# A change to a kernel

A Trainium2 kernel in raw Bass. Each change is traced through the code before it is run; then its result is given, and at the end why.

## The inputs

From the reference program:

~~~python
kernel_name = 'mk_gnn_resnorm_d1_gnn_r8_2b60a8'
~~~

The reference program's inputs, by name, type and shape:

~~~text
x: float32 [1250, 512]
src: int32 [40000]
dst: int32 [40000]
edge_attr_3: float32 [40000, 3]
edge_weight: float32 [40000]
L0_gnn_W1: float32 [128, 128]
L0_gnn_b1: float32 [128]
L0_gnn_W2: float32 [20, 384]
L0_gnn_b2: float32 [384]
L0_gnn_W3: float32 [128, 384]
L0_gnn_b3: float32 [384]
L0_gnn_U: float32 [128, 128]
L0_gnn_V: float32 [128, 128]
L0_gnn_Wu1: float32 [256, 128]
L0_gnn_bu1: float32 [128]
L0_gnn_Wu2: float32 [128, 384]
L0_gnn_bu2: float32 [384]
~~~

## The kernel

This version passes the check below. Parts that the changes do not touch are left out, as marked.

~~~python
from contextlib import ExitStack
import concourse.bass as bass
from concourse import mybir
import numpy as np
F32 = mybir.dt.float32
BF16 = mybir.dt.bfloat16
I32 = mybir.dt.int32
U16 = mybir.dt.uint16
F16 = mybir.dt.float16
ALU = mybir.AluOpType
ACT = mybir.ActivationFunctionType
AX = mybir.AxisListType
P = 128
R_CUT = 1.4415
N_RBF = 20
# ... lines 16 to 18 left out
TJ = 4
GE = TJ * P
SPAN = 32
GROUP = 6
WIDE = 8
SLOT_PAIRS = 8
STAGES = 4
KEY_STEP = 4096
QUAD = 4
PIECE_PAIRS = 20
CELL = 84
WINDOW = 64
STACK_BUFS = 4
# ... lines 32 to 36 left out
TABLES = 6
WORK_TABLES = 4
def build(nc, x, src, dst, ea, ew, W1, b1, W2, b2, W3, b3, U, V, Wu1, bu1, Wu2, bu2, out):
    N, D = x.shape
    E = src.shape[0]
    C = W1.shape[0]
    C3 = 3 * C
    TW = C3 + 2 * C
    NW = -(-N // P)
    NFULL = N // P
    NTAIL = N - NFULL * P
    NT = -(-E // P)
    NGF = E // GE
# ... lines 50 to 55 stand in the diff
    QUADS = -(-PAIRS // 2)
    PIECES = -(-PAIRS // PIECE_PAIRS)
    PIECE_TILES = 2 * PIECE_PAIRS
    PIECE_QUADS = PIECE_TILES // QUAD
    GP = GROUP // 2
    NG = -(-PAIRS // GP)
    LG = PAIRS // GP
    NCOL = GR * TJ
    LAST_BASE = N
# ... lines 65 to 70 stand in the diff
    SUM_ROWS = P * ZB * 256 // C
    THIRD = -(-NPAD // 3)
    SUMMED_BY = [-(-((w + 1) * P * E // N + MARGIN) // (GROUP * P)) for w in range(EARLY_BLOCKS)]
    FIRST_SLOT = [GP * n + 8 + (GP * n) % 2 for n in SUMMED_BY]
    assert all(b - a >= 14 for a, b in zip(FIRST_SLOT, FIRST_SLOT[1:])) and FIRST_SLOT[-1] + 14 < PAIRS
    assert NG * GROUP <= NCOL and 4 * (LAST_BASE + SPAN) <= SUM_ROWS and 4 * NPAD <= SUM_ROWS and TCOL % 2 == 0
# ... lines 77 to 80 left out
    with ExitStack() as ctx:
        def sb(name, shape, dt=F32):
            return ctx.enter_context(nc.sbuf_tensor(name, shape, dt))
        def sem(name):
            return ctx.enter_context(nc.semaphore(name))
        psum = ctx.enter_context(nc.psum_tensor("psum", [P, 8, 512], F32))
        bank = [psum[:, i, :] for i in range(8)]
# ... lines 88 to 90 left out
            def cut(self, width, dt=F32, rows=P):
                words = width if dt in (F32, I32) else -(-width // 2)
                a = self.ap[0:rows, self.at:self.at + words]
                self.at += words
                assert self.at <= self.width
                if dt in (BF16, F16, U16):
                    return a.bitcast(dt)[:, 0:width]
                return a if dt == F32 else a.bitcast(dt)
        scratch = sb("scratch", [P, SCRATCH])
        work = sb("work", [P, NW * D + 2 * TJ * TW])
# ... lines 101 to 103 left out
        ident = sb("ident", [P, P])
# ... lines 105 to 110 left out
        zeros_bf = sb("zeros_bf", [P, 512], BF16)
        w1 = sb("w1", [P, C])
        w3 = sb("w3", [P, C3])
        u_uv = sb("u_uv", [P, 2, C])
# ... lines 115 to 121 left out
        harmonic = sb("harmonic", [P, N_RBF])
        half_pi = sb("half_pi", [P, 1])
        least_square = sb("least_square", [P, 1])
        r_c = sb("r_c", [P, NCOL])
        coef_c = sb("coef_c", [P, NCOL])
        xw = sb("xw", [P, NW, D])
        dst_c = sb("dst_c", [P, NCOL])
        src_c = sb("src_c", [P, NCOL], I32)
        sh_c = sb("sh_c", [P, NCOL])
        slow_c = sb("slow_c", [P, NCOL], F16)
        rel_c = sb("rel_c", [P, NCOL])
# ... lines 133 to 136 left out
        step_b = sb("step_b", [P, NG])
        next_base = sb("next_base", [P, 1])
        lane_diff = sb("lane_diff", [P, SPAN], F16)
# ... lines 140 to 143 left out
        r_rad, r_work, r_side = regions()
# ... lines 145 to 149 left out
        bias_less = r_rad.cut(2 * C3, rows=3)
        ones_row = r_rad.cut(P, rows=1)
        level = r_rad.cut(6)
        node_no_i = r_rad.cut(P, I32)
        key_no_i = r_rad.cut(KEYS, I32)
        lane_i = r_rad.cut(1, I32)
# ... lines 156 to 163 stand in the diff
        widest = r_rad.cut(1, rows=1)
        row_i = r_rad.cut(1, I32)
        row_f = r_rad.cut(1)
        least = r_rad.cut(TJ, rows=GR)
        most = r_rad.cut(TJ, rows=GR)
        uT = r_rad.cut(C)
        harmonic_i = r_rad.cut(N_RBF, I32)
        STARTS = r_rad.at
        src_i = r_work.cut(GE, I32, rows=GR)
        dst_i = r_work.cut(GE, I32, rows=GR)
# ... lines 174 to 176 left out
        src_f = r_work.cut(GE, rows=GR)
        dst_f = r_work.cut(GE, rows=GR)
        dst_hi_f = r_work.cut(GE, rows=GR)
        cut_c = r_work.cut(NCOL)
        r_work.cut(NW * D + 2 * TJ * TW - WORK_TABLES * TW - r_work.at)
        x_in = xw
# ... lines 183 to 189 stand in the diff
        x1T, x1_new, h1T = ([r_work.cut(n)] for n in (D, D, C))
        covered = x1T[0][:, 0:NCOL]
        r_work.cut(NW * D + 2 * TJ * TW - 2 * 2 * TW - r_work.at)
        rows = [r.cut(2 * TW).rearrange("p (j f) -> p j f", j=2) for r in (r_work,) * 2 + (r_side,) * (SLOT_PAIRS - 2)]
# ... lines 194 to 202 left out
        shift = r_rad.cut(NG * SPAN).rearrange("p (n m) -> p n m", n=NG)
# ... lines 204 to 206 left out
        r_rad, r_work, r_side = regions()
# ... lines 208 to 211 left out
        many_f = r_rad.cut(1, rows=1)
        many = r_rad.cut(1, I32, rows=1)
        r_work.cut(NW * D + 2 * TJ * TW - 2 * 2 * TW)
        y = r_work.cut(2 * D).rearrange("p (b f) -> p b f", b=2)
# ... lines 216 to 231 stand in the diff
        sums_in = [sem(f"sums_in{b}") for b in range(2)]
# ... lines 233 to 239 stand in the diff
        LATE_BANKS = (4, 5, 7, 0)
        EARLY = len(EARLY_BANKS)
        def out_bank(d):
            return EARLY_BANKS[d] if d < EARLY else LATE_BANKS[d - EARLY]
        def block_bank(w):
            return bank[7] if w < EARLY_BLOCKS else bank[4 + w - EARLY_BLOCKS]
# ... lines 246 to 255 left out
        def through(n, b, of=2):
            return (n + of - 1 - b) // of
# ... lines 258 to 284 left out
        def _(sp):
# ... lines 286 to 292 left out
            sp.wait_ge(S["edge_pads"], 1)
            load_rows(r_r, ew, 1, S["ld_r"])
            sp.wait_ge(S["edge_pads"], 5)
            for a, b_, width in ((dst_i, dst, 1), (dst_hi_i, dst, 1), (src_i, src, 1)):
                load_rows(a, b_, width, S["ld_edges"])
            load_rows(ea_r, ea.rearrange("e k -> (e k)"), 3, S["ld_attr"])
            sp.wait_ge(S["w2_clear"], 1)
            for lo in (0, WINDOW):
                sp.dma_start(wb[lo:lo + 3 * N_RBF, :], W2.unsqueeze(0).to_broadcast((3, N_RBF, C3))).then_inc(S["ld_w2"], 16)
            sp.dma_start(wb[WINDOW + 3 * N_RBF:WINDOW + 3 * N_RBF + 3, :], on_rows(b2, 3)).then_inc(S["ld_w2"], 16)
            sp.dma_start(bias_f[:, C3:2 * C3], on_rows(bu2, 3)).then_inc(S["ld_w2"], 16)
# ... lines 304 to 309 stand in the diff
            sp.wait_ge(S["tables_made"], 5)
            sp.wait_ge(S["sums_zeroed"], 16)
            def nodes_of(n):
                sp.reg_load(at_reg, base_i[0:1, n:n + 1])
                at = sp.snap(at_reg, min_val=0, max_val=LAST_BASE)
                return sum_nodes[bass.ds(at, SPAN), :, :]
# ... lines 316 to 342 left out
            with more_passes(sp):
                with sp.Fori(0, EXTRA) as r:
# ... lines 345 to 354 left out
                    sp.wait_ge(L["hot_made"], 2 * LG)
                    sp.wait_ge(L["counted"], LG)
                    sp.wait_ge(L["summed"], PAIRS)
# ... lines 358 to 363 stand in the diff
                    sp.wait_ge(L["combined"], LG)
                    sp.wait_ge(L["sums_taken"], LG)
                    sp.wait_ge(L["counts_taken"], LG)
                    sp.wait_ge(L["table_step"], TABLE_STEPS)
                    into = nodes_of(0)
                    sp.dma_start(total[0:SPAN, :], into.rearrange("n k c -> n (k c)")).then_inc(L["start_in"], 16)
# ... lines 370 to 401 left out
        def _(pool):
            g = nc.gpsimd
            g.memset(r_r, 1.0).then_inc(S["edge_pads"], 1)
            g.memset(x_in[:, NFULL, :], 0.0).then_inc(S["x_pads"], 1)
            g.memset(wb, 0.0).then_inc(S["w2_clear"], 1)
            g.memset(dst_i, -1).then_inc(S["edge_pads"], 1)
            g.memset(dst_hi_i, 2 * NPAD).then_inc(S["edge_pads"], 1)
            g.memset(src_i, 0).then_inc(S["edge_pads"], 1)
            g.memset(ea_r, 0.0).then_inc(S["edge_pads"], 1)
            g.iota(row_i, pattern=[[0, 1]], base=0, channel_multiplier=1).then_inc(S["bias_step"], 1)
            g.memset(ident[:, :], 0.0).then_inc(S["pool_const"], 1)
# ... lines 413 to 418 stand in the diff
            g.tensor_scalar(level[0:3, 0:1], row_f[0:3, :], 1.0, None, ALU.is_ge).then_inc(S["bias_step"], 1)
            g.tensor_scalar(level[0:3, 1:2], row_f[0:3, :], 2.0, None, ALU.is_ge).then_inc(S["bias_step"], 1)
            pool.wait_ge(S["bias_step"], 4)
            def split_bias(lo, hi, at):
                f, high_, less = bias_f[:, lo:hi], bias_high[:, lo:hi], bias_less[:, lo:hi]
                for k in range(2):
                    g.tensor_copy(high_, f).then_inc(S["bias_step"], 1)
                    pool.wait_ge(S["bias_step"], at + 3 * k + 1)
                    g.tensor_scalar(less, high_, level[0:3, k:k + 1], None, ALU.mult).then_inc(S["bias_step"], 1)
# ... lines 428 to 430 left out
                g.tensor_copy(bias_parts[:, lo:hi], f).then_inc(S["bias_made"], 1)
            pool.wait_ge(S["ld_b3"], 16)
            split_bias(0, C3, 4)
            g.iota(lane_i, pattern=[[0, 1]], base=0, channel_multiplier=1).then_inc(S["pool_const"], 1)
# ... lines 435 to 441 stand in the diff
                ins.then_inc(S["pool_step"], 1)
                pool.wait_ge(S["pool_step"], pool_steps[0])
            from_ = [0] + SUMMED_BY + [NG]
# ... lines 445 to 454 stand in the diff
            then(g.tensor_copy(lane, lane_i))
            then(g.tensor_scalar(lane_k, lane, -(SPAN - 1) / 2, 1.0 / SPAN, ALU.add, ALU.mult))
            then(g.tensor_scalar(lane_k, lane_k, MAGIC, MAGIC, ALU.add, ALU.subtract))
            then(g.tensor_scalar(lane_k, lane_k, -float(SPAN), None, ALU.mult))
            then(g.tensor_tensor(lane, lane, lane_k, ALU.add))
            then(g.tensor_scalar(lane_diff[:, :], node_no[:, 0:SPAN], lane, -1.0, ALU.subtract, ALU.mult))
            g.tensor_scalar(stack[:, :], lane_diff[:, :], 0.0, None, ALU.is_equal).then_inc(S["pool_const"], 1)
            g.tensor_copy(node_wide, node_no[:, :].unsqueeze(2).to_broadcast((P, P, WIDE))).then_inc(S["pool_const"], 1)
# ... lines 463 to 469 left out
            for k in range(2):
                g.tensor_copy(wb_high, wb).then_inc(S["w2_step"], 1)
                pool.wait_ge(S["w2_step"], 3 * k + 1)
                g.tensor_scalar(wb_less, wb_high, level[:, 2 + k:3 + k], None, ALU.mult).then_inc(S["w2_step"], 1)
                pool.wait_ge(S["w2_step"], 3 * k + 2)
                g.tensor_tensor(wb, wb, wb_less, ALU.subtract).then_inc(S["w2_step"], 1)
                pool.wait_ge(S["w2_step"], 3 * k + 3)
            g.tensor_copy(w2s[:, :], wb).then_inc(S["w2_made"], 1)
            split_bias(C3, 2 * C3, 10)
            def gather(i):
                if i >= SLOT_PAIRS:
                    pool.wait_ge(L["summed"], i - SLOT_PAIRS + 1)
                for j in range(2):
                    g.indirect_dma_start(
# ... lines 484 to 490 stand in the diff
                gather(i)
            with more_passes(pool), pool.Fori(0, EXTRA) as r:
# ... lines 493 to 495 left out
            def split(w):
                pool.wait_ge(S["update_hi"], w + 1)
                g.tensor_tensor(x1[:, w, :], x1[:, w, :], update_parts[:, w, 0, :], ALU.subtract).then_inc(S["update_less_hi"], 1)
                pool.wait_ge(S["update_mid"], w + 1)
                g.tensor_tensor(update_parts[:, w, 2, :], x1[:, w, :], update_parts[:, w, 1, :], ALU.subtract
                                ).then_inc(S["update_split"], 1)
# ... lines 502 to 504 left out
        def _(act):
            a = nc.scalar
            def load_x(lo, hi, done):
                a.dma_start(x_in[:, 0:NFULL, lo:hi], x[0:NFULL * P, lo:hi].rearrange("(w p) f -> p w f", p=P)).then_inc(done, 16)
                a.dma_start(x_in[0:NTAIL, NFULL, lo:hi], x[NFULL * P:N, lo:hi]).then_inc(done, 16)
            act.wait_ge(S["x_pads"], 1)
# ... lines 511 to 517 stand in the diff
                a.activation(hT[:, lo:hi], bank[5 + c][:, 0:hi - lo], ACT.Silu, bias=b1c[:, :]).then_inc(S["h_made"], 1)
            def take_attr(c):
                act.wait_ge(S["edges_turned"], 3 + c)
                a.copy(ea_c[:, c].rearrange("p (g j) -> p j g", j=TJ),
                       bank[(2, 3, 4)[c]][:, 0:NCOL].rearrange("p (j g) -> p j g", j=TJ)).then_inc(S["attr_taken"], 1)
            def take_filter(w):
                b = w % TABLES
                act.wait_ge(S["filter_made"], w + 1)
                if w >= TABLES:
                    act.wait_ge(table_stored[b], 16 * (w // TABLES))
                a.copy(table_out[b][:, C3:TW], filter_bank(w)[:, C:C3]).then_inc(S["table_rest_made"], 1)
            def store_table(w):
                act.wait_ge(S["table_vec_made"], w + 1)
                act.wait_ge(S["table_rest_made"], w + 1)
                a.dma_start(node_table[w * P:(w + 1) * P, :], table_out[w % TABLES]).then_inc(table_stored[w % TABLES], 16)
            def sine(p):
                act.wait_ge(L["turn_made"], p + 1)
                a.activation(piece_cells(p, 1), piece_cells(p, 1), ACT.Sin, scale=TWO_PI).then_inc(L["sin_made"], 1)
            def copy_wave(p):
                act.wait_ge(L["wave_made"], p + 1)
                if p >= 2:
                    act.wait_ge(L["stack_turned"], PIECE_QUADS * (p - 1))
                a.copy(piece_cells(p, 3), piece_cells(p, 1)).then_inc(L["wave_copied"], 1)
            def take_stack(q):
                act.wait_ge(L["stack_turned"], q + 1)
                if q >= STACK_BUFS:
                    act.wait_ge(L["basis_made"], 2 * (q - STACK_BUFS) + 2)
                a.copy(stacks[:, q % STACK_BUFS].rearrange("p t e -> p (t e)"), bank[7]).then_inc(L["stack_taken"], 1)
            words, spans = NW * TCOL // 2, 5
            def zero_counts(k):
                act.wait_ge(S["edges_turned"], 5)
                act.wait_ge(S["span_made"], 2)
# ... lines 550 to 556 stand in the diff
            a.copy(src_f, src_i).then_inc(S["edges_float"], 1)
            a.copy(dst_f, dst_i).then_inc(S["edges_float"], 1)
            for w in range(1, 3):
                take_filter(w)
                store_table(w - 1)
            for c in range(3):
                take_attr(c)
            for w in range(3, NW):
                take_filter(w)
                store_table(w - 1)
                if 4 <= w < 4 + spans:
                    zero_counts(w - 4)
            store_table(NW - 1)
            sine(0)
            copy_wave(0)
# ... lines 572 to 578 stand in the diff
            def key_offsets(i):
                b = i % 2
# ... lines 581 to 708 left out
        def _(dve):
            v = nc.vector
            steps = [0]
            def then(ins):
                steps[0] += 1
                ins.then_inc(S["dve_step"], 1)
                dve.wait_ge(S["dve_step"], steps[0])
# ... lines 716 to 720 left out
            v.memset(ones_row, 1.0).then_inc(S["dve_const"], 1)
            v.memset(ones_col[:, :], 1.0).then_inc(S["dve_const"], 1)
            v.memset(cells[:, :, :, 4 * N_RBF:CELL], 1.0).then_inc(S["cells_set"], 1)
            def columns(ap):
                return ap.rearrange("p (g j) -> p j g", j=TJ)
            def turned(i, rows_=P):
                return bank[i][0:rows_, 0:NCOL].rearrange("p (j g) -> p j g", j=TJ)
            def by_group(ap):
                return ap[:, 0:NG * GROUP].rearrange("p (n i) -> p n i", i=GROUP)
            dve.wait_ge(S["r_turned"], 1)
# ... lines 731 to 742 stand in the diff
                v.tensor_tensor(table_out[b][:, 0:C3].rearrange("p (k c) -> p k c", k=3),
# ... lines 744 to 750 stand in the diff
                if p >= 2:
                    dve.wait_ge(L["stack_turned"], PIECE_QUADS * (p - 1))
                    dve.wait_ge(L["wave_copied"], p - 1)
                v.tensor_tensor(piece_cells(p, 1), per_edge(r_c, p),
                                harmonic[:, :].unsqueeze(1).to_broadcast((P, PIECE_TILES, N_RBF)), ALU.mult
                                ).then_inc(L["angle_made"], 1)
            def near(p):
                dve.wait_ge(L["angle_made"], p + 1)
                v.tensor_scalar(piece_cells(p, 2), piece_cells(p, 1), MAGIC, MAGIC, ALU.add, ALU.subtract
                                ).then_inc(L["turn_near"], 1)
            def remainder(p):
                dve.wait_ge(L["turn_near"], p + 1)
                v.tensor_tensor(piece_cells(p, 1), piece_cells(p, 1), piece_cells(p, 2), ALU.subtract
                                ).then_inc(L["turn_made"], 1)
            def scaled(p):
                dve.wait_ge(L["sin_made"], p + 1)
                v.tensor_tensor(piece_cells(p, 1), piece_cells(p, 1), per_edge(coef_c, p), ALU.mult
                                ).then_inc(L["wave_made"], 1)
            def less_high(p):
                dve.wait_ge(L["wave_made"], p + 1)
                v.tensor_tensor(piece_cells(p, 2), piece_cells(p, 1), high_half(p, 1), ALU.subtract
                                ).then_inc(L["less_high_made"], 1)
            def low_part(p):
# ... lines 774 to 806 stand in the diff
                into = lower[1][:, 0:NG] if 2 * far < NG else base_f
                then(v.tensor_tensor(into, lower[0][:, 0:NG], lower[0][:, far:far + NG], ALU.min))
                lower.reverse()
                far *= 2
            v.tensor_copy(base_f[:, LG:NG], base_f[:, LG - 1:LG].to_broadcast((1, NG - LG))).then_inc(S["base_made"], 1)
            table_vec(5)
            dve.wait_ge(S["base_made"], 1)
            dve.wait_ge(S["need_set"], EARLY_BLOCKS + 1)
            v.tensor_tensor(top_f[:, NG:2 * NG], need_f, base_f, ALU.subtract).then_inc(S["dve_step"], 1)
            steps[0] += 1
# ... lines 817 to 837 stand in the diff
                v.tensor_tensor(step_b[:, 1:NG], base_b[:, 1:NG], base_b[:, 0:NG - 1], ALU.subtract).then_inc(step, 1)
                v.tensor_copy(base_i[:, :], base_b[0:1, :]).then_inc(step, 1)
# ... lines 840 to 853 stand in the diff
                t, b = tiles_of(n), n % 2
                T = t.stop - t.start
                if n >= 2:
                    dve.wait_ge(L["summed"], pairs_by(n - 2))
                v.tensor_tensor(hot[:, b, 0:T, 0, :], node_no[:, 0:SPAN].unsqueeze(1).to_broadcast((P, T, SPAN)),
                                rel_c[:, t].unsqueeze(2).to_broadcast((P, T, SPAN)), ALU.is_equal).then_inc(L["hot_made"], 1)
                dve.wait_ge(L["hot_made"], 2 * n + 1)
                v.tensor_tensor(hot[:, b, 0:T, 1:4, :], hot[:, b, 0:T, 0:1, :].to_broadcast((P, T, 3, SPAN)),
                                ea_c[:, :, t].rearrange("p k j -> p j k").unsqueeze(3).to_broadcast((P, T, 3, SPAN)),
                                ALU.mult).then_inc(L["hot_made"], 1)
# ... lines 864 to 870 left out
            def messages(i, rows_in):
# ... lines 872 to 880 left out
                vec = rows[s][:, :, 0:C3].rearrange("p j (k c) -> p j k c", k=3)
                v.tensor_tensor(vec, vec, psum[:, q, 0:C].unsqueeze(2).to_broadcast((P, 2, 3, C)), ALU.mult
                                ).then_inc(L["products_made"], 1)
            base_reg = dve.alloc_register("first_node_of_group")
            def add_counts(n):
# ... lines 886 to 891 stand in the diff
                v.tensor_tensor(into, into, bank[6][:, 0:KEYS].rearrange("p (s d) -> p s d", s=NW), ALU.add
                                ).then_inc(L["counts_taken"], 1)
# ... lines 894 to 912 left out
            def update(w):
# ... lines 914 to 918 left out
                v.tensor_tensor(x1[:, w, 0:C3].rearrange("p (c k) -> p c k", k=3),
                                kept(vu, w).rearrange("p (c k) -> p c k", k=3),
                                first.unsqueeze(2).to_broadcast((P, C, 3)), ALU.mult).then_inc(B["update_made"], 1)
                dve.wait_ge(B["dot_scaled"], w + 1)
                v.tensor_tensor(x1[:, w, C3:D], dot, third, ALU.add).then_inc(B["update_made"], 1)
            block_steps = [(new_x1, at_slots(0)), (products, at_slots(9)), (dots, at_slots(10)), (update, at_slots(13))]
            steps_at = [(angles, piece_slots(0)), (near, piece_slots(1)), (remainder, piece_slots(2)),
                        (scaled, piece_slots(3)), (less_high, piece_slots(4)), (low_part, piece_slots(5))]
            def message_pass(rows_in=None):
                if rows_in is not None:
# ... lines 929 to 941 stand in the diff
                        sender_hots(n)
                    if i % GP == 2 and n + 1 < LG:
                        receiver_hots(n + 1)
                    for step, slots in steps_at:
                        if i in slots:
                            step(slots[i])
                    if rows_in is None:
                        for step, slots in reversed(block_steps):
                            if i in slots:
# ... lines 951 to 960 stand in the diff
                dve.reg_mov(reg, 32 * through(PAIRS, s, SLOT_PAIRS))
            with more_passes(dve):
                with dve.Fori(0, EXTRA) as r:
# ... lines 964 to 968 left out
                    step = L["table_step"]
                    v.tensor_scalar(covered, rel_c[:, :], float(SPAN), None, ALU.is_lt).then_inc(step, 1)
# ... lines 971 to 991 left out
                v.tensor_copy(countsT[:, 0, w, :], counts[:, w, 0:NPAD]).then_inc(S["counts_split"], 1)
# ... lines 993 to 1007 left out
            v.tensor_scalar(many, many_f, 255.5, None, ALU.is_gt).then_inc(S["many_set"], 1)
# ... lines 1009 to 1024 left out
            for w in range(NW):
# ... lines 1026 to 1034 left out
                v.tensor_scalar(st[:, 8:9], st[:, 7:8], EPS, None, ALU.add).then_inc(S["var_made"], 1)
                dve.wait_ge(S["std_made"], w + 1)
                v.reciprocal(st[:, 10:11], st[:, 9:10]).then_inc(S["ln_scale"], 1)
                dve.wait_ge(S["ln_scale"], w + 1)
                v.tensor_scalar(xw[:, w, :], res, st[:, 6:7], st[:, 10:11], ALU.subtract, ALU.mult).then_inc(S["y_made"], 1)
        @block.tensor
# ... lines 1041 to 1046 stand in the diff
                last = turn_(bank[4][:, j * GR:(j + 1) * GR], r_r[:, j * P:(j + 1) * P], ident[0:GR, 0:GR])
            last.then_inc(S["r_turned"], 1)
            pe.wait_ge(S["ld_s"], 32)
            for c in range(3):
                for i in range(4 * c, min(NW, 4 * c + 4)):
                    last = turn_(bank[5 + c][:, (i % 4) * P:(i % 4 + 1) * P], x_in[:, i, C3:D], ident[:, :])
                last.then_inc(S["s_turned"], 1)
            pe.wait_ge(S["ld_table_weights"], 48)
            for c, (lo, hi) in enumerate(THIRDS):
                pe.wait_ge(S["s_taken"], c + 1)
                mm(bank[5 + c][:, 0:hi - lo], w1[:, :], sT[:, lo:hi], start=True, stop=True).then_inc(S["z_made"], 1)
            def filter_of(w):
                pe.wait_ge(S["h_made"], min(3, max(w, w // 4) + 1))
# ... lines 1060 to 1090 stand in the diff
            turn_(bank[2][:, 0:C], u_uv[:, 0, :], ident[:, :]).then_inc(S["uv_turned"], 1)
            pe.wait_ge(S["uv_taken"], 1)
            mm(bank[3][:, 0:C], uT, v_sb[:, :], start=True, stop=True).then_inc(S["uv_made"], 1)
# ... lines 1094 to 1097 left out
            def turn_stack(q, read_first=None):
                if q % PIECE_QUADS == 0:
                    pe.wait_ge(L["low_made"], q // PIECE_QUADS + 1)
# ... lines 1101 to 1107 left out
                for j in range(QUAD):
                    for h in range(2):
                        last = mm(bank[7][h * WINDOW:(h + 1) * WINDOW, j * P:(j + 1) * P], window(QUAD * q + j, h),
                                  ident_bf[:, :], start=True, stop=True)
                last.then_inc(L["stack_turned"], 1)
            def basis(i):
                pe.wait_ge(L["stack_taken"], i // 2 + 1)
                for j in range(2):
                    last = mm(bank[2 * (i % 2) + j][:, 0:C3], stacks[:, (i // 2) % STACK_BUFS, 2 * (i % 2) + j, :], w2s[:, :],
                              start=True, stop=True)
                last.then_inc(L["basis_made"], 1)
            def count(n, tiles):
# ... lines 1120 to 1124 left out
                for t in tiles:
                    last = mm(bank[6][:, 0:KEYS], src_hot[:, n % 2, :, t], key_hot[:, n % 2, t, :],
                              start=t == 0, stop=True, skip_group_check=True)
                if tiles.stop == 2 * pairs_by(n) - GROUP * n:
                    last.then_inc(L["counted"], 1)
# ... lines 1130 to 1135 stand in the diff
            def add_up(i):
                n, b, s = group_of(i), 4 + group_of(i) % 2, i % SLOT_PAIRS
                first, t = i == GP * n, 2 * (i - GP * n)
# ... lines 1139 to 1146 left out
                for k in range(3):
                    for j in range(2):
                        last = mm(bank[b][(2 + j) * SPAN:(3 + j) * SPAN, k * C:(k + 1) * C], hot[:, n % 2, t + j, 1 + k, :],
                                  rows[s][:, j, 4 * C:5 * C], start=first and k == 0, stop=True, skip_group_check=True)
                last.then_inc(L["summed"], 1)
            def combine(n):
                pe.wait_ge(L["copied"], n + 1)
                for k in range(4):
                    last = mm(bank[4 + n % 2][k * SPAN:(k + 1) * SPAN, 0:C], stack[:, :], total[:, k * C:(k + 1) * C],
                              start=True, stop=True, skip_group_check=True)
                last.then_inc(L["combined"], 1)
            def turn_x1(w):
                pe.wait_ge(B["x1_made"], 2 * w + 2)
                for i in range(4):
                    last = turn_(block_bank(w)[:, i * P:(i + 1) * P], kept(x1_new, w)[:, i * P:(i + 1) * P], ident[:, :])
                last.then_inc(B["x1T_turned"], 1)
            def vectors(w, h, done):
                for i in range(3):
                    last = mm(block_bank(w)[:, i * C:(i + 1) * C], kept(x1T, w)[:, i * C:(i + 1) * C], u_uv[:, h, :],
# ... lines 1166 to 1173 left out
            def turn_norms(w):
# ... lines 1175 to 1177 left out
                for k in range(3):
                    last = mm(block_bank(w)[:, 0:C], squares[:, k, :], ident[:, :], start=k == 0, stop=k == 2)
# ... lines 1180 to 1247 left out
            def degrees(w):
                pe.wait_ge(S["counts_split"], w + 1)
                for c in range(3):
                    n = min(THIRD, NPAD - c * THIRD)
                    last = mm(bank[6][0:1, 0:n], ones_col[:, :], countsT[:, 0, w, c * THIRD:c * THIRD + n],
# ... lines 1253 to 1255 left out
            def second_messages(d, s, r=0):
                n = P if s < NFULL else NTAIL
                for k in range(3):
                    last = mm(bank[out_bank(d)], countsT[0:n, r, s, d * P:(d + 1) * P], update_parts[0:n, s, k, :],
# ... lines 1260 to 1308 left out
~~~

## The check

Each version is built for the chip and then run in the instruction-level simulator with its race detector on. The run must end, and the outputs must be finite and agree with the reference within bounds. A version can fail by a data race, a semaphore race, a deadlock, NaN or inf, wrong values, a read of memory that it has not written, or a refusal by the build. The simulator fills memory that was never written with NaN and refuses most reads of bytes that still belong to an earlier tile.

## Change 1, to the kernel above

~~~diff
--- before.py
+++ after.py
@@ -50,6 +50,7 @@
     ETAIL = E - NGF * GE
     GR = 81
     NPAD = NW * P
+    V_PARTS = ((0, 3), (3, 6), (6, NFULL))
     THIRDS = ((0, 512), (512, 1024), (1024, NPAD))
     WINDOWS = ((0, 4), (4, 8), (8, NW))
     PAIRS = -(-NT // 2)
@@ -65,6 +66,8 @@
     TCOL = N + SPAN
     EXTRA = -(-N // SPAN)
     TABLE_STEPS = 10
+    SOON = 6
+    SHIFT_SLOT = 12
     FAR = 2.0 ** 20
     KEYS = NW * SPAN
     ZB = 21
@@ -156,8 +159,6 @@
         lane = r_rad.cut(1)
         lane_k = r_rad.cut(1)
         lower = [r_rad.cut(2 * NG, rows=1) for _ in range(2)]
-        lows = r_rad.cut(NCOL, rows=1)
-        highs = r_rad.cut(NCOL, rows=1)
         base_f = r_rad.cut(NG, rows=1)
         top_f = r_rad.cut(2 * NG, rows=1)
         need_f = r_rad.cut(NG, rows=1)
@@ -183,7 +184,6 @@
         sT = r_side.cut(NPAD)
         hT = r_side.cut(NPAD)
         table_out = [r.cut(TW) for r in (r_work,) * WORK_TABLES + (r_side,) * (TABLES - WORK_TABLES)]
-        src_col = rel_c[:, :]
         r_rad, r_work, r_side = regions()
         counts_flat = r_work.cut(NW * TCOL, U16)
         counts = counts_flat.rearrange("p (s d) -> p s d", s=NW)
@@ -216,16 +216,17 @@
         sums_again = r_work.cut(SUM_BUFS * D).rearrange("p (b f) -> p b f", b=SUM_BUFS)
         update_parts = r_side.cut(NW * 3 * D, BF16).rearrange("p (w k f) -> p w k f", w=NW, k=3)
         stat = r_side.cut(NW * 12).rearrange("p (w f) -> p w f", w=NW)
-        names = """ld_s ld_v ld_r ld_edges ld_attr ld_w2 ld_b3 ld_table_weights ld_uv ld_weights edge_pads x_pads w2_clear
-        cells_set pool_const pool_step dve_const half_pi_set dve_step r_turned r_taken cos_in cos_done w2_step
+        names = """ld_s ld_r ld_edges ld_attr ld_w2 ld_b3 ld_table_weights ld_uv ld_weights edge_pads x_pads w2_clear
+        cells_set harmonic_set pool_const pool_step dve_const half_pi_set dve_step r_turned r_taken cos_in cos_done w2_step
         w2_made bias_step bias_made edges_float edges_turned edges_taken attr_taken span_made span_turned
-        span_taken base_made base_spread base_taken ranges_set tables_made s_turned s_taken z_made h_made
+        base_made base_spread base_taken ranges_set tables_made s_turned s_taken z_made h_made
         filter_made table_vec_made table_rest_made uv_turned uv_taken uv_made uv_set sums_zeroed counts_zeroed
         carry_zeroed pass_done pass_seen pass_begun pass_go bases_read need_set again_ready again_seen again_begun again_go
-        residual_made counts_split degree_made many_set rest_made update_hi update_less_hi update_mid
+        lower_set residual_made counts_split degree_made many_set rest_made update_hi update_less_hi update_mid
         update_split window_done res_made ln_stats ln_mean var_made std_made ln_scale y_made y_stored""".split()
         S = {n: sem(n) for n in names}
         table_stored = [sem(f"table_stored{b}") for b in range(TABLES)]
+        ld_v = [sem(f"ld_v{k}") for k in range(len(V_PARTS))]
         block_names = """x1_made x1T_turned x1T_taken u_made u_taken v_made v_taken v_squared norm_turned norm_made gate_taken z1_made
         h1_made gate_made prod_made dot_made dot_scaled update_made""".split()
         B = {n: sem(n) for n in block_names}
@@ -233,7 +234,7 @@
         sums_back = [sem(f"sums_back{b}") for b in range(SUM_BUFS)]
         loop_names = """products_made basis_made src_hot_made key_off_made key_hot_made hot_made counted summed
         copied combined sums_taken counts_taken table_step stored start_in angle_made turn_near turn_made sin_made wave_made
-        wave_copied less_high_made low_made stack_turned stack_taken""".split()
+        wave_copied less_high_made low_made shift_made stack_turned stack_taken""".split()
         L = {n: sem(n) for n in loop_names}
         gathered = [sem(f"gathered{s}") for s in range(SLOT_PAIRS)]
         EARLY_BANKS = (7, 0, 1, 2, 3, 6)
@@ -304,6 +305,7 @@
             sp.dma_start(u_uv[:, 0, :], U).then_inc(S["ld_uv"], 16)
             sp.dma_start(v_sb[:, :], V).then_inc(S["ld_uv"], 16)
             sp.wait_ge(S["dve_const"], 2)
+            sp.wait_ge(S["table_vec_made"], NW - 2)
             sp.dma_start(sum_rows.rearrange("(p b r) c -> p b (r c)", p=P, b=ZB),
                          zeros_bf[:, :].bitcast(F32).unsqueeze(1).to_broadcast((P, ZB, 256))).then_inc(S["sums_zeroed"], 16)
             at_reg = sp.alloc_register("first_node")
@@ -358,6 +360,7 @@
                     for name in ("angle_made", "turn_near", "turn_made", "sin_made", "wave_made", "wave_copied", "less_high_made",
                                  "low_made"):
                         sp.wait_ge(L[name], PIECES)
+                    sp.wait_ge(L["shift_made"], 1)
                     sp.wait_ge(L["stack_turned"], QUADS)
                     sp.wait_ge(L["stack_taken"], QUADS)
                     sp.wait_ge(L["copied"], LG)
@@ -413,6 +416,11 @@
             pool.wait_ge(S["pool_const"], 1)
             g.affine_select(out=ident[:, :], in_=ident[:, :], compare_op=ALU.not_equal, fill=1.0, base=0,
                             pattern=[[-1, P]], channel_multiplier=1).then_inc(S["pool_const"], 1)
+            g.iota(harmonic_i, pattern=[[1, N_RBF]], base=1, channel_multiplier=0).then_inc(S["harmonic_set"], 1)
+            pool.wait_ge(S["harmonic_set"], 1)
+            g.tensor_copy(harmonic[:, :], harmonic_i).then_inc(S["harmonic_set"], 1)
+            pool.wait_ge(S["harmonic_set"], 2)
+            g.tensor_scalar(harmonic[:, :], harmonic[:, :], 1.0 / (2 * R_CUT), None, ALU.mult).then_inc(S["harmonic_set"], 1)
             pool.wait_ge(S["bias_step"], 1)
             g.tensor_copy(row_f, row_i).then_inc(S["bias_step"], 1)
             pool.wait_ge(S["bias_step"], 2)
@@ -435,7 +443,6 @@
             g.iota(key_no_i.rearrange("p (s d) -> p s d", s=NW), pattern=[[KEY_STEP, NW], [1, SPAN]], base=0,
                    channel_multiplier=0).then_inc(S["pool_const"], 1)
             g.iota(node_no_i, pattern=[[1, P]], base=0, channel_multiplier=0).then_inc(S["pool_const"], 1)
-            g.iota(harmonic_i, pattern=[[1, N_RBF]], base=1, channel_multiplier=0).then_inc(S["pool_const"], 1)
             g.memset(total[:, :], 0.0).then_inc(S["carry_zeroed"], 1)
             def then(ins):
                 pool_steps[0] += 1
@@ -445,10 +452,8 @@
             for w in range(EARLY_BLOCKS + 1):
                 g.memset(need_f[:, from_[w]:from_[w + 1]], float(w * P + SPAN - 1 if w else 0)).then_inc(S["need_set"], 1)
             pool_steps = [0]
-            pool.wait_ge(S["pool_const"], 6)
+            pool.wait_ge(S["pool_const"], 5)
             g.tensor_copy(ident_bf[:, :], ident[:, :]).then_inc(S["pool_const"], 1)
-            then(g.tensor_copy(harmonic[:, :], harmonic_i))
-            g.tensor_scalar(harmonic[:, :], harmonic[:, :], 1.0 / (2 * R_CUT), None, ALU.mult).then_inc(S["pool_const"], 1)
             then(g.tensor_copy(node_no[:, :], node_no_i))
             pool.sem_inc(S["pool_const"], 1)
             g.tensor_copy(key_no[:, :], key_no_i).then_inc(S["pool_const"], 1)
@@ -484,7 +489,7 @@
                         out=rows[i % SLOT_PAIRS][:, j, :], out_offset=None, in_=node_table,
                         in_offset=bass.IndirectOffsetOnAxis(ap=src_c[:, 2 * i + j:2 * i + j + 1], axis=0)
                     ).then_inc(gathered[i % SLOT_PAIRS], 16)
-            pool.wait_ge(S["edges_taken"], 3)
+            pool.wait_ge(S["edges_taken"], 2)
             for b in range(TABLES):
                 pool.wait_ge(table_stored[b], 16 * through(NW, b, TABLES))
             for i in range(PAIRS):
@@ -511,7 +516,15 @@
             load_x(C3, D, S["ld_s"])
             for to, from_ in ((w1[:, :], W1), (b1c[:, :], b1.rearrange("(p a) -> p a", a=1)), (w3[:, :], W3)):
                 a.dma_start(to, from_).then_inc(S["ld_table_weights"], 16)
-            load_x(0, C3, S["ld_v"])
+            for k, (lo, hi) in enumerate(V_PARTS):
+                a.dma_start(x_in[:, lo:hi, 0:C3], x[lo * P:hi * P, 0:C3].rearrange("(w p) f -> p w f", p=P)).then_inc(ld_v[k], 16)
+            a.dma_start(x_in[0:NTAIL, NFULL, 0:C3], x[NFULL * P:N, 0:C3]).then_inc(ld_v[-1], 16)
+            for c, (lo, hi) in enumerate(THIRDS):
+                act.wait_ge(S["s_turned"], c + 1)
+                a.copy(sT[:, lo:hi], bank[5 + c][:, 0:hi - lo]).then_inc(S["s_taken"], 1)
+            act.wait_ge(S["cos_in"], 1)
+            act.wait_ge(S["half_pi_set"], 1)
+            a.activation(cut_c, cut_c, ACT.Sin, bias=half_pi[:, :], scale=-float(np.pi / R_CUT)).then_inc(S["cos_done"], 1)
             for c, (lo, hi) in enumerate(THIRDS):
                 act.wait_ge(S["z_made"], c + 1)
                 act.wait_ge(S["ld_table_weights"], 48)
@@ -550,7 +563,31 @@
                 lo, hi = k * words // spans, (k + 1) * words // spans
                 a.copy(work[:, lo:hi], zeros_bf[:, 0:1].to_broadcast((P, hi - lo))).then_inc(S["counts_zeroed"], 1)
             take_filter(0)
-            act.wait_ge(S["cos_in"], 1)
+            act.wait_ge(S["ld_edges"], 16 * 6)
+            a.copy(src_f, src_i).then_inc(S["edges_float"], 1)
+            a.copy(dst_f, dst_i).then_inc(S["edges_float"], 1)
+            take_filter(1)
+            take_filter(2)
+            sine(0)
+            for w in range(3):
+                store_table(w)
+            for w in range(3, NW):
+                take_filter(w)
+                if w > 3:
+                    store_table(w - 1)
+                if w == 4:
+                    for c in range(3):
+                        take_attr(c)
+                if w > 4:
+                    zero_counts(w - 5)
+            store_table(NW - 1)
+            copy_wave(0)
+            act.wait_ge(S["uv_turned"], 1)
+            a.copy(uT, bank[2][:, 0:C]).then_inc(S["uv_taken"], 1)
+            act.wait_ge(S["uv_made"], 1)
+            a.copy(u_uv[:, 1, :], bank[3][:, 0:C]).then_inc(S["uv_set"], 1)
+            for b in range(WORK_TABLES, TABLES):
+                act.wait_ge(table_stored[b], 16 * through(NW, b, TABLES))
             act.wait_ge(S["half_pi_set"], 1)
             a.activation(cut_c, cut_c, ACT.Sin, bias=half_pi[:, :], scale=-float(np.pi / R_CUT)).then_inc(S["cos_done"], 1)
             act.wait_ge(S["ld_edges"], 16 * 6)
@@ -572,7 +609,7 @@
             for b in range(WORK_TABLES, TABLES):
                 act.wait_ge(table_stored[b], 16 * through(NW, b, TABLES))
             act.wait_ge(S["half_pi_set"], 3)
-            act.wait_ge(S["pool_const"], 12)
+            act.wait_ge(S["pool_const"], 10)
             act.wait_ge(S["w2_made"], 1)
             act.wait_ge(S["bias_made"], 2)
             act.wait_ge(S["tables_made"], 5)
@@ -731,12 +768,10 @@
             v.tensor_copy(columns(r_c[:, :]), turned(4)).then_inc(S["r_taken"], 1)
             dve.wait_ge(S["r_taken"], 1)
             v.tensor_scalar(cut_c, r_c[:, :], R_CUT, None, ALU.min).then_inc(S["cos_in"], 1)
-            for c, (lo, hi) in enumerate(THIRDS):
-                dve.wait_ge(S["s_turned"], c + 1)
-                v.tensor_copy(sT[:, lo:hi], bank[5 + c][:, 0:hi - lo]).then_inc(S["s_taken"], 1)
             def table_vec(w):
                 b = w % TABLES
-                dve.wait_ge(S["ld_v"], 32)
+                part = [k for k, (lo, hi) in enumerate(V_PARTS) if lo <= min(w, NFULL - 1) < hi][0]
+                dve.wait_ge(ld_v[part], 32 if part == len(V_PARTS) - 1 else 16)
                 dve.wait_ge(S["table_rest_made"], w + 1)
                 if w >= TABLES:
                     dve.wait_ge(table_stored[b], 16 * (w // TABLES))
@@ -744,7 +779,6 @@
                                 x_in[:, w, 0:C3].rearrange("p (c k) -> p k c", k=3),
                                 filter_bank(w)[:, 0:C].unsqueeze(1).to_broadcast((P, 3, C)),
                                 ALU.mult).then_inc(S["table_vec_made"], 1)
-            then(v.reciprocal(coef_c[:, :], r_c[:, :]))
             def per_edge(ap, p):
                 return ap[:, p * PIECE_TILES:(p + 1) * PIECE_TILES].unsqueeze(2).to_broadcast((P, PIECE_TILES, N_RBF))
             def angles(p):
@@ -774,33 +808,36 @@
                 dve.wait_ge(L["less_high_made"], p + 1)
                 v.tensor_tensor(piece_cells(p, 0), piece_cells(p, 2), high_half(p, 2), ALU.subtract
                                 ).then_inc(L["low_made"], 1)
+            dve.wait_ge(S["harmonic_set"], 3)
+            angles(0)
+            near(0)
+            remainder(0)
+            then(v.reciprocal(coef_c[:, :], r_c[:, :]))
+            v.memset(next_base[:, :], 0.0).then_inc(S["dve_const"], 1)
+            v.memset(step_b[:, 0:1], 0.0).then_inc(S["base_taken"], 1)
+            v.memset(lower[0], 2.0 * NPAD).then_inc(S["lower_set"], 1)
+            v.memset(lower[1], 2.0 * NPAD).then_inc(S["lower_set"], 1)
+            dve.wait_ge(S["cos_done"], 1)
+            half = 0.5 * float(np.sqrt(np.float32(2.0 / R_CUT)))
+            then(v.tensor_scalar(cut_c, cut_c, 1.0, half, ALU.add, ALU.mult))
+            then(v.scalar_tensor_tensor(out=cut_c, in0=r_c[:, :], scalar=R_CUT, in1=cut_c, op0=ALU.is_lt, op1=ALU.mult))
+            then(v.tensor_tensor(coef_c[:, :], cut_c, coef_c[:, :], ALU.mult))
+            table_vec(0)
+            table_vec(1)
+            table_vec(2)
             dve.wait_ge(S["edges_float"], 2)
             then(v.tensor_copy(dst_hi_f, dst_hi_i))
             v.tensor_reduce(most[:, :], dst_f.rearrange("g (j f) -> g j f", j=TJ), AX.X, ALU.max).then_inc(S["span_made"], 1)
             v.tensor_reduce(least[:, :], dst_hi_f.rearrange("g (j f) -> g j f", j=TJ), AX.X, ALU.min).then_inc(S["span_made"], 1)
-            table_vec(0)
             dve.wait_ge(S["edges_turned"], 2)
             v.tensor_copy(columns(dst_c[:, :]), turned(0)).then_inc(S["edges_taken"], 1)
             v.tensor_copy(columns(src_c[:, :]), turned(1)).then_inc(S["edges_taken"], 1)
-            v.tensor_copy(columns(src_col), turned(1)).then_inc(S["edges_taken"], 1)
-            table_vec(1)
-            table_vec(2)
-            v.memset(next_base[:, :], 0.0).then_inc(S["dve_const"], 1)
-            dve.wait_ge(S["cos_done"], 1)
-            half = 0.5 * float(np.sqrt(np.float32(2.0 / R_CUT)))
-            then(v.tensor_scalar(cut_c, cut_c, 1.0, half, ALU.add, ALU.mult))
-            then(v.scalar_tensor_tensor(out=cut_c, in0=r_c[:, :], scalar=R_CUT, in1=cut_c, op0=ALU.is_lt, op1=ALU.mult))
             table_vec(3)
-            then(v.tensor_tensor(coef_c[:, :], cut_c, coef_c[:, :], ALU.mult))
             dve.wait_ge(S["span_turned"], 1)
-            v.tensor_copy(columns(lows), turned(0, 1)).then_inc(S["span_taken"], 1)
-            v.tensor_copy(columns(highs), turned(1, 1)).then_inc(S["span_taken"], 1)
-            dve.wait_ge(S["span_taken"], 2)
-            then(v.memset(lower[0], 2.0 * NPAD))
-            then(v.memset(lower[1], 2.0 * NPAD))
-            v.tensor_reduce(lower[0][:, 0:NG], by_group(lows), AX.X, ALU.min).then_inc(S["dve_step"], 1)
+            dve.wait_ge(S["lower_set"], 2)
+            v.tensor_reduce(lower[0][:, 0:NG], by_group(bank[0][0:1, :]), AX.X, ALU.min).then_inc(S["dve_step"], 1)
             steps[0] += 1
-            then(v.tensor_reduce(top_f[:, 0:NG], by_group(highs), AX.X, ALU.max))
+            then(v.tensor_reduce(top_f[:, 0:NG], by_group(bank[1][0:1, :]), AX.X, ALU.max))
             table_vec(4)
             far = 1
             while far < NG:
@@ -817,21 +854,21 @@
             then(v.tensor_tensor(top_f[:, 0:NG], top_f[:, 0:NG], base_f, ALU.subtract))
             then(v.tensor_reduce(widest, top_f, AX.X, ALU.max))
             v.tensor_scalar(rounds[:, :], widest, float(SPAN), None, ALU.is_ge).then_inc(S["ranges_set"], 1)
-            dve.wait_ge(S["edges_taken"], 3)
-            then(v.tensor_scalar(sh_c[:, :], src_col, -(P - 1) / 2, 1.0 / P, ALU.add, ALU.mult))
             table_vec(6)
+            dve.wait_ge(S["edges_taken"], 2)
+            then(v.tensor_scalar(sh_c[:, :], src_c[:, :], -(P - 1) / 2, 1.0 / P, ALU.add, ALU.mult))
             then(v.tensor_scalar(sh_c[:, :], sh_c[:, :], MAGIC, MAGIC, ALU.add, ALU.subtract))
-            then(v.scalar_tensor_tensor(out=slow_c[:, :], in0=sh_c[:, :], scalar=-float(P), in1=src_col, op0=ALU.mult, op1=ALU.add))
             table_vec(7)
+            then(v.scalar_tensor_tensor(out=slow_c[:, :], in0=sh_c[:, :], scalar=-float(P), in1=src_c[:, :], op0=ALU.mult, op1=ALU.add))
             table_vec(8)
-            dve.wait_ge(S["pool_const"], 12)
-            angles(0)
-            near(0)
-            remainder(0)
+            scaled(0)
+            table_vec(9)
             dve.wait_ge(S["base_spread"], 1)
             v.tensor_copy(base_b[:, :], bank[0][:, 0:NG]).then_inc(S["base_taken"], 1)
-            dve.wait_ge(S["base_taken"], 1)
-            v.memset(step_b[:, 0:1], 0.0).then_inc(S["base_taken"], 1)
+            dve.wait_ge(S["base_taken"], 2)
+            def shifts(lo, hi):
+                return v.tensor_tensor(shift[:, lo:hi, :], lane_diff[:, :].unsqueeze(1).to_broadcast((P, hi - lo, SPAN)),
+                                       step_b[:, lo:hi].unsqueeze(2).to_broadcast((P, hi - lo, SPAN)), ALU.is_equal)
             def edge_tables(step, n):
                 v.tensor_tensor(by_group(rel_c), by_group(dst_c), base_b[:, :].unsqueeze(2).to_broadcast((P, NG, GROUP)),
                                 ALU.subtract).then_inc(step, 1)
@@ -840,14 +877,11 @@
                 dve.wait_ge(step, n + 3)
                 v.scalar_tensor_tensor(out=less_key[:, 0:NG * GROUP], in0=sh_c[:, 0:NG * GROUP], scalar=-float(KEY_STEP),
                                        in1=rel_c[:, 0:NG * GROUP], op0=ALU.mult, op1=ALU.subtract).then_inc(step, 1)
-                v.tensor_tensor(shift, lane_diff[:, :].unsqueeze(1).to_broadcast((P, NG, SPAN)),
-                                step_b[:, :].unsqueeze(2).to_broadcast((P, NG, SPAN)), ALU.is_equal).then_inc(step, 1)
+                shifts(0, SOON).then_inc(step, 1)
                 dve.wait_ge(step, n + 5)
-            table_vec(9)
             dve.wait_ge(S["dve_const"], 5)
+            dve.wait_ge(S["pool_const"], 10)
             edge_tables(S["tables_made"], 0)
-            dve.wait_ge(S["uv_turned"], 1)
-            v.tensor_copy(uT, bank[2][:, 0:C]).then_inc(S["uv_taken"], 1)
             def tiles_of(n):
                 return slice(GROUP * n, 2 * pairs_by(n))
             def receiver_hots(n):
@@ -886,6 +920,8 @@
                 dve.reg_load(base_reg, base_i[0:1, n:n + 1])
                 at = dve.snap(base_reg, min_val=0, max_val=LAST_BASE)
                 dve.wait_ge(L["counted"], n + 1)
+                if n == 0:
+                    dve.wait_ge(S["counts_zeroed"], 5)
                 if n:
                     dve.wait_ge(L["counts_taken"], n)
                 into = counts[:, :, bass.ds(at, SPAN)]
@@ -929,13 +965,15 @@
                     angles(0)
                     near(0)
                     remainder(0)
-                scaled(0)
+                    scaled(0)
                 less_high(0)
                 low_part(0)
                 receiver_hots(0)
                 for i in range(PAIRS):
                     messages(i, rows_in)
                     n = i // GP
+                    if i == SHIFT_SLOT:
+                        shifts(SOON, NG).then_inc(L["shift_made"], 1)
                     if i % GP == 1 and n >= 2:
                         add_counts(n - 2)
                     if i % GP == 1 and n < LG:
@@ -951,10 +989,6 @@
                                 step(slots[i])
                 for n in range((PAIRS - 2) // GP - 1, LG):
                     add_counts(n)
-            dve.wait_ge(S["uv_made"], 1)
-            v.tensor_copy(u_uv[:, 1, :], bank[3][:, 0:C]).then_inc(S["uv_set"], 1)
-            dve.wait_ge(S["counts_zeroed"], 5)
-            dve.wait_ge(S["uv_set"], 1)
             message_pass()
             rows_in = [dve.alloc_register(f"rows_in_slot{s}") for s in range(SLOT_PAIRS)]
             for s, reg in enumerate(rows_in):
@@ -1041,6 +1075,11 @@
         def _(pe):
             mm = nc.tensor.matmul
             turn_ = nc.tensor.transpose
+            def idle_products(n):
+                for _ in range(n):
+                    mm(bank[3], zeros_bf[:, 0:P], zeros_bf[:, :], start=True, stop=True)
+            pe.wait_ge(S["dve_const"], 4)
+            idle_products(10)
             pe.wait_ge(S["pool_const"], 2)
             pe.wait_ge(S["ld_r"], 32)
             for j in range(TJ):
@@ -1060,31 +1099,37 @@
                 if w >= FILTER_BANKS:
                     pe.wait_ge(S["table_vec_made"], w - FILTER_BANKS + 1)
                 mm(filter_bank(w)[:, 0:C3], hT[:, w * P:(w + 1) * P], w3[:, :], start=True, stop=False)
+                if w == 0:
+                    pe.wait_ge(S["bias_made"], 1)
                 mm(filter_bank(w)[:, 0:C3], ones_bf[:, 0:P], bias_parts[:, 0:C3], start=False, stop=True).then_inc(S["filter_made"], 1)
-            pe.wait_ge(S["bias_made"], 1)
-            pe.wait_ge(S["dve_const"], 4)
             filter_of(0)
             filter_of(1)
-            pe.wait_ge(S["ld_attr"], 32)
+            filter_of(2)
+            idle_products(4)
             ea_k = ea_r.rearrange("g (e k) -> g e k", k=3)
             pe.wait_ge(S["edges_float"], 2)
-            for i, a in enumerate((dst_f, src_f, ea_k[:, :, 0], ea_k[:, :, 1], ea_k[:, :, 2])):
+            def turn_edges(i, a):
                 for j in range(TJ):
                     last = turn_(bank[i][:, j * GR:(j + 1) * GR], a[:, j * P:(j + 1) * P], ident[0:GR, 0:GR])
                 last.then_inc(S["edges_turned"], 1)
-            for w in range(2, 4):
-                filter_of(w)
+            turn_edges(0, dst_f)
+            turn_edges(1, src_f)
+            filter_of(3)
+            pe.wait_ge(S["ld_attr"], 32)
+            for k in range(3):
+                turn_edges(2 + k, ea_k[:, :, k])
             pe.wait_ge(S["span_made"], 2)
-            pe.wait_ge(S["edges_taken"], 3)
+            pe.wait_ge(S["edges_taken"], 2)
             for i, a in enumerate((least, most)):
+                to = bank[i][0:1, 0:NCOL].rearrange("p (g j) -> p j g", j=TJ)
                 for j in range(TJ):
-                    last = turn_(bank[i][0:1, j * GR:(j + 1) * GR], a[:, j:j + 1], ident[0:GR, 0:GR])
+                    last = turn_(to[:, j, :], a[:, j:j + 1], ident[0:GR, 0:GR])
             last.then_inc(S["span_turned"], 1)
-            for w in range(4, 7):
+            for w in range(4, 8):
                 filter_of(w)
             pe.wait_ge(S["base_made"], 1)
             mm(bank[0][:, 0:NG], ones_row, base_f, start=True, stop=True).then_inc(S["base_spread"], 1)
-            for w in range(7, NW):
+            for w in range(8, NW):
                 filter_of(w)
             pe.wait_ge(S["attr_taken"], 3)
             pe.wait_ge(S["ld_uv"], 32)
@@ -1130,6 +1175,8 @@
             def carry(n):
                 if n:
                     pe.wait_ge(L["copied"], n)
+                if n == SOON:
+                    pe.wait_ge(L["shift_made"], 1)
                 for k, part in enumerate((2, 3, 0, 1)):
                     mm(bank[4 + n % 2][part * SPAN:(part + 1) * SPAN, k * C:(k + 1) * C], shift[:, n, :],
                        total[:, k * C:(k + 1) * C], start=False, stop=True, skip_group_check=True)
~~~

### Trace

1. Hunks in diff order:
- New constants: `V_PARTS`, `SOON = 6`, `SHIFT_SLOT = 12`.
- `lows`, `highs` and `src_col` are dropped.
- Semaphores: `ld_v` becomes a list; `harmonic_set`, `lower_set` and `shift_made` are added; `span_taken` goes.
- SP: a wait on `table_vec_made` before the zeroing DMA, and a `shift_made` wait in the loop.
- Pool: the harmonic constant moves earlier; `pool_const` waits drop from 6 to 5 and from 12 to 10; `edges_taken` drops from 3 to 2.
- ACT, 511: x loads split, `sT` copies taken over, and the `cut_c` Sin moved early.
- ACT, 550: a new ordering of filter, store, attribute, zeroing and u/v work is inserted; only `act.wait_ge(S["cos_in"], 1)` is removed.
- DVE: reordered prologue; the span reduce reads banks 0 and 1 directly; `shift` is built in two parts.
- PE: `idle_products` into bank 3, reordered filters and edge turns, and a carry wait at n == SOON.

2. Does the `pool_const` count still reach 10? The increments dropped are the `harmonic_i` iota and the `harmonic` scale, two in all, so 12 becomes 10. The earlier wait loses the iota alone, so 6 becomes 5. `edges_taken` now has two increments (`dst_c`, `src_c`), matching the waits for 2. All three counts agree.

3. Who writes `harmonic` before `angles(0)`? Pool does, in three steps, each waiting on the one before. DVE holds at `dve.wait_ge(S["harmonic_set"], 3)`. That read is ordered.

4. `V_PARTS`: for w = 0 the part is 0 and the wait is 16. For w = 4 the part is 1, wait 16. For w = 9, min(9, NFULL-1) falls in part 2, whose semaphore receives the main load and the tail, wait 32. Each part has its own semaphore, and both DMAs of the last part must land for 32. Good.

5. Split `shift`: groups 0 to 5 are built in `edge_tables`. The rest are written at i == 12, before `shift_made`; PE waits at n == 6 before reading `shift[:, 6, :]`. Later carries follow in PE order. Closed for the first pass.

6. Does the prologue advance as far as the first `store_table(NW - 1)`? ACT copies `sT` after each `s_turned`, so PE makes z. DVE sets `cos_in` after `r_turned`, which PE gives before the s turns, so `cos_done` arrives. `sine(0)` needs `turn_made`, issued by DVE before `table_vec(0)`. PE turns dst and src before `filter_of(3)`. `take_attr` at w == 4 waits for turns that PE issues before filter 4. `base_spread` follows filter 7, and DVE has done `table_vec(4)` and then `table_vec(5)` without needing it. `scaled(0)` precedes `table_vec(9)`, so `copy_wave(0)` completes. PE reaches `uv_turned` after `attr_taken` 3. No cycle appears in the printed lines.

7. What follows the inserted ACT block? The hunk's trailing context is the old `a.activation(cut_c, cut_c, ACT.Sin, ...)` and the old `ld_edges` wait. The kernel text after them (`a.copy(src_f, src_i)`, the loop `for w in range(1, 3)`, `take_attr`, `for w in range(3, NW)` with `zero_counts(w - 4)`, `store_table(NW - 1)`, `sine(0)`, `copy_wave(0)`) is not marked removed. The next hunk's offset (572 to 609, +37 against +13 before this one) equals 24 net new lines, 25 added less one. So the old sequence is retained, and ACT runs the whole table prologue twice.

8. Does anything hold the second run back? Its waits are thresholds already met: `half_pi_set` 1, `ld_edges` 96, `filter_made` w+1, `table_vec_made` w+1. None needs a fresh increment, so it does not hang; it simply repeats its writes.

9. Which memory does it collide with? The code before it waits for `table_stored[4]` and `table_stored[5]` only. NW is 10 here: the last `table_vec` is 9, and `zero_counts(w - 5)` gives its five spans for w = 5 to 9. With TABLES = 6, buffers 0 to 3 last held blocks 6 to 9, whose stores may still be in flight. The second `take_filter(1)` has w < TABLES, so it takes no `table_stored` wait and executes `a.copy(table_out[1][:, C3:TW], filter_bank(1)[:, C:C3])`. The store of block 7 issued from `table_out[1]` reads those bytes and nothing orders the copy after it. The DMA page of the Trainium skill states that only the full completion count tells that a DMA is done.

10. Buffers 4 and 5: these are cut from `r_side`, as are `rows[2]` onward after `regions()` restarts. Pool waits for `table_stored[b]` at `16 * through(NW, b, TABLES)`, counts the first run satisfies, then issues `gather(i)` into `rows`. The second `take_filter(4)` and `take_filter(5)` write `table_out` there meanwhile. The gathers also read `node_table` while the second `store_table(w)` writes it. These are unordered SBUF and DRAM accesses.

11. PSUM: the second `take_filter` reads filter banks after PE has moved on. `turn_stack(0)` writes bank 7 once `low_made` is 1, which the first run already permits. Where `filter_bank` lies is left out, so this conflict is not relied on.

12. `zero_counts` and `cut_c`: both lie in `work`. The first `zero_counts` covers from offset 0; the retained Sin on `cut_c` then runs on bytes likely already reassigned to `counts`. DVE's `counts_zeroed` wait of 5 is met by the first run, although the second zeroes again. The exact offset is partly left out.

13. Values can be hurt too: the second `store_table(0)` sends `table_out[0]`, whose vector columns the first run left with block 6. Further, `table_stored[0]` can have block 6's store and the repeat of block 0 outstanding together, so Pool's wait for 32 can be met by a mixture. Both are consequences of the same retained block.

14. Weighing: the counts and moved reads elsewhere close, and no deadlock or illegal operand was found. The retained ACT sequence overwrites table buffers during outstanding DMAs and rewrites `node_table` while it is gathered. Unordered accesses are met at the start of the repeated work, ahead of the wrong values (visible only at the end) and of the mixed semaphore increments. The forecast is a data race.

Verdict before the run: it fails with a data race (chance of passing: 3 in 100).

### Result

The version failed with a data race.

~~~text
RaceCondition: Single-core race (core 0)
WRITE(work) without proper synchronization with prior op READ(work) that updates table_stored1 to 32, but this WRITE only waited on table_stored1 >= 16. The prior op is SDMA packets on HWDGE queue of Activation (qActDynamicHW) engines 0,1,2,3,4,5,6,7,8,9,10,11,12,13,14,15 (#16 on engine 0).
Prior Instruction I-5358 : ACT DMACopy wait:S[table_rest_made]>=8 out=[dt.float32@node_table_set+573440:[[640, 128], [1, 640]]] in=[dt.float32@work_set+8320:[[10240, 128], [1, 640]]] queue=qActDynamicHW mode=Copy oob_is_err=True cce_op=AluOpType.bypass single_packet=False ant_dge_precooked=True  update:S[table_stored1]+=16
Current Instruction I-5388 : ACT TensorCopy wait:S[filter_made]>=2 out=[dt.float32@work_set+8704:[[10240, 128], [1, 256]]] in=[dt.float32@psum_set+3200:[[4096, 128], [1, 256]]]  update:S[table_rest_made]++1
~~~

## Trying a fix

Step 9 found this fault. I-5358 is the store of block 7 from `table_out[1]` (`table_rest_made` >= 8, offset 8320, raising `table_stored1` to 32); I-5388 is the retained `take_filter(1)`, at 8320 + 384 = 8704. The repeated sequence must go, because its work is already done.

~~~diff
--- before.py
+++ after.py
@@ -587,24 +587,4 @@
             act.wait_ge(S["uv_made"], 1)
             a.copy(u_uv[:, 1, :], bank[3][:, 0:C]).then_inc(S["uv_set"], 1)
-            for b in range(WORK_TABLES, TABLES):
-                act.wait_ge(table_stored[b], 16 * through(NW, b, TABLES))
-            act.wait_ge(S["half_pi_set"], 1)
-            a.activation(cut_c, cut_c, ACT.Sin, bias=half_pi[:, :], scale=-float(np.pi / R_CUT)).then_inc(S["cos_done"], 1)
-            act.wait_ge(S["ld_edges"], 16 * 6)
-            a.copy(src_f, src_i).then_inc(S["edges_float"], 1)
-            a.copy(dst_f, dst_i).then_inc(S["edges_float"], 1)
-            for w in range(1, 3):
-                take_filter(w)
-                store_table(w - 1)
-            for c in range(3):
-                take_attr(c)
-            for w in range(3, NW):
-                take_filter(w)
-                store_table(w - 1)
-                if 4 <= w < 4 + spans:
-                    zero_counts(w - 4)
-            store_table(NW - 1)
-            sine(0)
-            copy_wave(0)
             for b in range(WORK_TABLES, TABLES):
                 act.wait_ge(table_stored[b], 16 * through(NW, b, TABLES))
~~~

The patch leaves one table sequence on ACT, with one `sine(0)`, one `copy_wave(0)` and five spans of zeroing. The early Sin, the new order and the `table_stored` waits for buffers 4 and 5 stay. The printed waits then close without a cycle. The main risk is a fault hidden behind the first: `base_taken` now reaches 1 at the `step_b` memset, and a left-out reader of that count or of the moved scratch cuts could be short. A pass is still likely. Chance of passing: 82 in 100.

The patched version passed the check.

The run confirms that the message and every other failure of the check are gone in the simulator; the patched version was not run on a chip. The patch cures the fault by removing the second writer, adds no wait and gives up no part of the change. The forecast's doubt about left-out readers of `base_taken` and left-out scratch cuts was a guess, and the check met no fault there. No hunk was tested alone.

## Why change 1 failed

The deciding rule stands on the DMA page of the Trainium skill: data is known to have moved only at the full completion count, and issue order on ACT's queue does not give it. Before the change, `take_filter(1)` ran once, ahead of any store from `table_out[1]`, and `take_filter(7)` waited for block 1's store.

A chip would be harmed too. The DMA can read overwritten bytes, and from the code the retained `store_table(0)` can send block 6's contents to block 0's rows (not run).

The trace in hindsight. The forecast was right. Step 7 decided it, by seeing that the old block stays and confirming it with the hunk offsets. Step 9 named the exact pair.

Step 9 has one false phrase: "waits for `table_stored[4]` and `table_stored[5]` only". `take_filter(6)` to `take_filter(9)` had already waited for `table_stored[0]` to `[3]` at 16; what was missing was 32. Step 7 overstates with "the whole table prologue twice": `take_filter(0)` stands before the inserted lines and runs once. Step 1 lists the drop from 12 to 10 under Pool, but those `pool_const` waits are on ACT and DVE.

The collisions of steps 10 and 13 follow from the same block and are gone in the patched version; no run shows them. Steps 11 and 12 rest partly on left-out lines, as they say. The pass of the patched version settles in the simulator, for the paths that it ran, the doubts of steps 2 to 6 about counts, split `shift` and deadlock.

To carry over. When a diff moves an engine's sequence by adding a new copy, check that the old copy is really removed. If it stays, ask whether the repeat still has the right data, and check each repeated write against every earlier read or write of the same bytes, and each repeated read against every earlier write of them. Where the earlier access is a DMA, a wait for its full completion count gives the order.
